# A change to a kernel

A Trainium2 kernel in Tile for eight cores. Each change is traced through the code before it is run; then its result is given, and at the end why.

## The inputs

From the reference program:

~~~python
kernel_name = 'mk_adj_preln_d2_adj_512_130db9'
_drawn_inputs = setup_float32
def setup_float32(seed: int = 0):
    np.random.seed(seed)
    _w = jnp.asarray
    def _rec_inputs():
        import jax
        import jax.numpy as jnp
        _gk = jax.random.key(0)
        x = 7.22e-05 + 1 * jax.random.normal(jax.random.fold_in(_gk, 1), (64, 256, 512), jnp.float32)
        _a = jax.random.bernoulli(jax.random.fold_in(_gk, 2), 0.125, (64, 256, 256))
        _a = jnp.logical_or(_a, jnp.swapaxes(_a, -1, -2))
        _a = jnp.logical_or(_a, jnp.eye(256, dtype=bool))
        _af = _a.astype(jnp.float32)
        _af = _af * jax.random.uniform(jax.random.fold_in(_gk, 3), (64, 256, 256), jnp.float32, 0.05, 1)
        adj = _af
        return x, adj
    x, adj = _rec_inputs()
    def _L0_gnn_setup():
        import jax, jax.numpy as jnp
        import numpy as np
        B, N, D = (8, 2048, 512)
        key = jax.random.key(0)
        ks = jax.random.split(key, 8)
        scale = 0.5 / np.sqrt(D)
        x = jax.random.normal(ks[0], (B, N, D), dtype=jnp.float32)
        adj = jax.random.uniform(ks[1], (B, N, N), dtype=jnp.float32)
        Wq_w = jax.random.normal(ks[2], (D, D), dtype=jnp.float32) * scale
        Wk_w = jax.random.normal(ks[3], (D, D), dtype=jnp.float32) * scale
        Wv_w = jax.random.normal(ks[4], (D, D), dtype=jnp.float32) * scale
        Wq_b = jnp.zeros((D,), dtype=jnp.float32)
        Wk_b = jnp.zeros((D,), dtype=jnp.float32)
        Wv_b = jnp.zeros((D,), dtype=jnp.float32)
        return {'x': x, 'adj': adj, 'Wq_w': Wq_w, 'Wq_b': Wq_b, 'Wk_w': Wk_w, 'Wk_b': Wk_b, 'Wv_w': Wv_w, 'Wv_b': Wv_b}
    _L0_gnn_all = _L0_gnn_setup()
    _L0_gnn_in = {k: v for k, v in _L0_gnn_all.items() if k in ('Wq_w', 'Wq_b', 'Wk_w', 'Wk_b', 'Wv_w', 'Wv_b', )}
    del _L0_gnn_all
    def _L1_gnn_setup():
        import jax, jax.numpy as jnp
        import numpy as np
        EPS = 1e-06
        key = jax.random.key(0)
        k1, k2, k3 = jax.random.split(key, 3)
        B, N, F, O = (8, 4096, 512, 512)
        x = jax.random.normal(k1, (B, N, F), dtype=jnp.float32)
        adj = jax.random.uniform(k2, (B, N, N), dtype=jnp.float32)
        W = jax.random.normal(k3, (O, 2 * F), dtype=jnp.float32) * (1.0 / np.sqrt(2 * F))
        return {'x': x, 'adj': adj, 'W': W}
    _L1_gnn_all = _L1_gnn_setup()
    _L1_gnn_in = {k: v for k, v in _L1_gnn_all.items() if k in ('W', )}
    del _L1_gnn_all
    return {
        "x": x,
        "adj": adj,
        "L0_gnn_Wq_w": _L0_gnn_in["Wq_w"],
        "L0_gnn_Wq_b": _L0_gnn_in["Wq_b"],
        "L0_gnn_Wk_w": _L0_gnn_in["Wk_w"],
        "L0_gnn_Wk_b": _L0_gnn_in["Wk_b"],
        "L0_gnn_Wv_w": _L0_gnn_in["Wv_w"],
        "L0_gnn_Wv_b": _L0_gnn_in["Wv_b"],
        "L1_gnn_W": _L1_gnn_in["W"],
    }
def setup_float32(seed=0):
    import zlib
    import numpy as np
    out = dict(_drawn_inputs(seed))
    spreads = {'L0_gnn_Wq_b': (0.0, 0.1), 'L0_gnn_Wk_b': (0.0, 0.1), 'L0_gnn_Wv_b': (0.0, 0.1)}
    factors = {}
    for name, (base, spread) in spreads.items():
        noise = np.random.default_rng([zlib.crc32(name.encode()), seed]).standard_normal(out[name].shape)
        drawn = base * np.exp(spread * noise) if base else spread * noise
        out[name] = jnp.asarray(drawn.astype(out[name].dtype))
    for name, factor in factors.items():
        out[name] = (out[name] * factor).astype(out[name].dtype)
    return out
def setup_inputs():
    return {k: jnp.asarray(v).astype(jnp.bfloat16) for k, v in setup_float32(0).items()}
~~~

## The kernel

This version passes the check below.

~~~python
import math
from concourse import mybir
from concourse.bass import MemoryType
from concourse.libnrt import (
    PhysicalAddress,
    get_dma_mask_from_physical,
    logical_to_physical_core_id,
)
from concourse.masks import make_identity
BF = mybir.dt.bfloat16
F32 = mybir.dt.float32
ACT = mybir.ActivationFunctionType
ALU = mybir.AluOpType
AX = mybir.AxisListType
NG = 8
LN_SCALE = 2.0**-40
P = 128
def input_shard_spec():
    s = ("core_a", "core_b", "hbm")
    return {"x": (s, None, None), "adj": (s, None, None)}
def kernel(tc, ins, outs):
    nc = tc.nc
    x, adj = ins["x"], ins["adj"]
    out = outs[0]
    groups = [list(range(8))]
    with (
        tc.tile_pool(name="const", bufs=1) as cpool,
        tc.tile_pool(name="inp", bufs=1) as ipool,
        tc.tile_pool(name="work", bufs=2) as wpool,
        tc.tile_pool(name="small", bufs=3) as spool,
        tc.tile_pool(name="mm", bufs=6, space=MemoryType.PSUM) as mpool,
        tc.tile_pool(name="tp", bufs=2, space=MemoryType.PSUM) as tpool,
    ):
        xs = [ipool.tile([P, 2, 512], BF, name=f"x{g}") for g in range(NG)]
        x0h = [xs[0][:, t] for t in range(2)]
        wk = [cpool.tile([P, 1, 512], BF, name=f"wk{i}") for i in range(2)]
        wk.append(wpool.tile([P, 2, 512], BF, tag="hT1", bufs=6, name="wk2"))
        wq = [cpool.tile([P, 1, 512], BF, name=f"wq{i}") for i in range(2)]
        wq.append(wpool.tile([P, 2, 512], BF, tag="hT1", bufs=6, name="wq2"))
        wvT = cpool.tile([P, 4, 512], BF, name="wvT")
        wT = cpool.tile([P, 8, 512], BF, name="wT")
        aTs = cpool.tile([P, 2, NG * 256], BF, name="aTs")
        bq = cpool.tile([P, 4], BF, name="bq")
        bv = cpool.tile([P, 512], BF, name="bv")
        def load_x(eng, g):
            eng.dma_start(out=xs[g][:], in_=x[g].rearrange("(t p) d -> p t d", p=P))
        wqd = ins["L0_gnn_Wq_w"][:, :].rearrange("(c p) d -> p c d", p=P)
        wkd = ins["L0_gnn_Wk_w"][:, :].rearrange("(c p) d -> p c d", p=P)
        E = mybir.EngineType
        with tc.manual_schedule(engines={E.SP, E.Activation}):
            x0d = x[0].rearrange("(t p) d -> p t d", p=P)
            for o in range(4):
                i, u = min(o, 2), o // 3
                nc.scalar.dma_start(out=wk[i][:, u], in_=wkd[:, o])
                nc.sync.dma_start(out=wq[i][:, u], in_=wqd[:, o])
                if o == 0:
                    nc.sync.dma_start(out=x0h[0], in_=x0d[:, 0])
                    nc.scalar.dma_start(out=x0h[1], in_=x0d[:, 1])
            nc.scalar.preload_act_table_set("natural_log_exp_and_others")
            for hf in range(2):
                nc.sync.dma_start_transpose(out=wvT[:, 2 * hf : 2 * hf + 2], in_=ins["L0_gnn_Wv_w"][:, hf * 256 : hf * 256 + 256])
            load_x(nc.sync, 1)
            nc.sync.dma_start(out=bv[:], in_=ins["L0_gnn_Wv_b"][:].rearrange("(o d) -> o d", o=1).to_broadcast([P, 512]))
            nc.sync.dma_start(out=bq[:], in_=ins["L0_gnn_Wq_b"][:].rearrange("(c p) -> p c", p=P),
                                allow_slow_non_contiguous=True)
            load_x(nc.sync, 2)
            nc.sync.dma_start_transpose(out=aTs[:], in_=adj[:].rearrange("g i j -> (g i) j"))
            for g in range(3, NG):
                load_x(nc.sync, g)
        ident = cpool.tile([P, P], BF, name="ident")
        make_identity(nc, ident[:])
        ones = cpool.tile([P, 1], BF, name="ones")
        nc.vector.memset(ones[:], 1.0)
        lnb = cpool.tile([P, 1], F32, name="lnb")
        nc.vector.memset(lnb[:], 1e-5 * LN_SCALE)
        expb = cpool.tile([P, 1], F32, name="expb")
        nc.vector.memset(expb[:], -20.0 * math.log(2.0))
        rounds = [(g, t) for g in range(NG - 2) for t in range(2)]
        recv = [ipool.tile([P, NG - 1, 512], BF, name=f"recv{g}_{t}") for g, t in rounds]
        pieces = [(g, t, ch) for g in range(NG - 2, NG) for t in range(2) for ch in range(2)]
        part = {p: ipool.tile([P, NG, 256], BF, name="part{}_{}_{}".format(*p)) for p in pieces}
        shared = [r[:] for r in recv] + [part[p][:, 1:] for p in pieces]
        osb = xs
        adn = {4: wq[0][:, 0, :], 5: wq[1][:, 0, :], 6: wk[0][:, 0, :], 7: wk[1][:, 0, :]}
        adn = {g: a.rearrange("p (t j) -> p t j", t=2) for g, a in adn.items()}
        def load_adn(g):
            nc.sync.dma_start(out=adn[g], in_=adj[g].rearrange("(t p) j -> p t j", p=P))
        def degrees(g):
            s = st[g]
            for n in ("deg", "rdeg"):
                s[n] = spool.tile([P, 2], F32, tag=n, name=n)
            if g in adn:
                nc.vector.tensor_reduce(out=s["deg"][:], in_=adn[g], op=ALU.add, axis=AX.X)
                nc.vector.tensor_scalar(s["deg"][:], s["deg"][:], 1e-6, None, ALU.max)
            else:
                nc.vector.tensor_scalar(s["deg"][:], s["dps"][:, 2:4], 1e-6, None, ALU.max)
            nc.vector.reciprocal(s["rdeg"][:], s["deg"][:])
        M = cpool.tile([P, 4, 512], BF, name="M")
        cvec = cpool.tile([P, 4], F32, name="cvec")
        st = [{} for _ in range(NG)]
        def aT(g, k, t):
            o = g * 256 + t * P
            return aTs[:, k, o : o + P]
        def rstd_of(mv, tag):
            rstd = spool.tile([P, 2], F32, tag=f"rs{tag}", bufs=2)
            nc.scalar.activation(rstd[:], mv[:, :, 1], ACT.Ln, bias=lnb[:], scale=LN_SCALE)
            nc.scalar.activation(rstd[:], rstd[:], ACT.Exp, bias=expb[:], scale=-0.5)
            return rstd
        def neg_mean(mv, rstd, tag):
            nmr = spool.tile([P, 2], F32, tag=f"nm{tag}", bufs=2)
            nc.vector.scalar_tensor_tensor(nmr[:], mv[:, :, 0], -1.0, rstd[:], ALU.mult, ALU.mult)
            return nmr
        def ln1_bn(g, t):
            s = st[g]
            if t == 0:
                s["sb1"] = spool.tile([P, 2, 6], F32, tag="st1", bufs=2, name="sb1")
                s["mv"] = spool.tile([P, 2, 2], F32, tag="mv1", bufs=2, name="mv1")
            nc.vector.bn_stats(s["sb1"][:, t, :], xs[g][:, t, :])
        def ln1_ag(g):
            for t in range(2):
                nc.vector.bn_aggr(st[g]["mv"][:, t, :], st[g]["sb1"][:, t, :])
        def ln1_rstd(g):
            st[g]["rstd"] = rstd_of(st[g]["mv"], "1")
        def ln1_b(g):
            s = st[g]
            s["nmr"] = neg_mean(s["mv"], s["rstd"], "1")
        def ln1_relu(g, t):
            s = st[g]
            if t == 0:
                s["h"] = wpool.tile([P, 2, 512], BF, tag="h1", name="h1")
            c = slice(t, t + 1)
            nc.scalar.activation(s["h"][:, t, :], xs[g][:, t, :], ACT.Relu, bias=s["nmr"][:, c], scale=s["rstd"][:, c])
        def relu1_dve(g, t):
            s = st[g]
            if "h" not in s:
                s["h"] = wpool.tile([P, 2, 512], BF, tag="h1", name="h1")
            c = slice(t, t + 1)
            h = s["h"][:, t, :]
            nc.vector.tensor_scalar(h, xs[g][:, t, :], s["rstd"][:, c], s["nmr"][:, c], ALU.mult, ALU.add)
            nc.vector.tensor_scalar(h, h, 0.0, None, ALU.max)
        def ln1_c(g):
            ln1_relu(g, 0)
            ln1_relu(g, 1)
        def transpose_h(h, tag, bufs):
            hT = wpool.tile([P, 2, 4, P], BF, tag=f"hT{tag}", bufs=bufs, name=f"hT{tag}")
            ps = tpool.tile([P, 2, 4, P], BF, tag="tp", name="tps")
            for t in range(2):
                for c in range(4):
                    nc.tensor.transpose(ps[:, t, c, :], h[:, t, c * P : (c + 1) * P], ident[:])
            nc.vector.tensor_copy(hT[:], ps[:])
            return hT
        def t1(g):
            st[g]["hT"] = transpose_h(st[g]["h"], "1", 6)
        def t1_halves(g):
            hT = st[g]["hT"] = wpool.tile([P, 2, 4, P], BF, tag="hT1", bufs=6, name="hT1")
            for t in range(2):
                ps = tpool.tile([P, 4, P], BF, tag="tp", name="tps")
                for c in range(4):
                    nc.tensor.transpose(ps[:, c, :], st[g]["h"][:, t, c * P : (c + 1) * P], ident[:])
                nc.vector.tensor_copy(hT[:, t], ps[:])
        def t1_dma(g):
            hT = st[g]["hT"] = wpool.tile([P, 2, 4, P], BF, tag="hT1", bufs=6, name="hT1")
            nc.sync.dma_start_transpose(out=hT[:].rearrange("p t c n -> p (t c) n"), in_=st[g]["h"][:].rearrange("p t d -> p (t d)"))
        def gproj_pe(g, hf):
            hT = st[g]["hT"]
            if hf == 0:
                st[g]["GT"] = wpool.tile([P, 4, 256], BF, tag="GT", name="GT")
            ps = st[g]["pg", hf] = mpool.tile([P, 2, 256], F32, tag="mm", name="pg")
            for e in range(2):
                d2 = hf * 2 + e
                for c in range(4):
                    nc.tensor.matmul(ps[:, e, :], M[:, c, d2 * P : (d2 + 1) * P], hT[:, :, c, :], start=(c == 0), stop=(c == 3))
        def gproj_ev(g, hf):
            for e in range(2):
                gproj_ev1(g, hf * 2 + e)
        def gproj_ev1(g, d2):
            nc.scalar.activation(st[g]["GT"][:, d2, :], st[g]["pg", d2 // 2][:, d2 % 2, :], ACT.Identity, bias=cvec[:, d2 : d2 + 1])
        def gproj(g):
            for hf in range(2):
                gproj_pe(g, hf)
                gproj_ev(g, hf)
        def vproj_pe(g, t):
            hT = st[g]["hT"]
            if t == 0:
                st[g]["V"] = wpool.tile([P, 2, 512], BF, tag="V", name="V")
            ps = st[g]["pv", t] = mpool.tile([P, 512], F32, tag="mm", name="pv")
            for c in range(4):
                nc.tensor.matmul(ps[:], hT[:, t, c, :], wvT[:, c, :], start=(c == 0), stop=(c == 3))
        def vproj_ev(g, t):
            nc.vector.tensor_tensor(st[g]["V"][:, t, :], st[g]["pv", t][:], bv[:], ALU.add)
        def vproj(g):
            for t in range(2):
                vproj_pe(g, t)
                vproj_ev(g, t)
        def scores_pe(g):
            hT, GT = st[g]["hT"], st[g]["GT"]
            ps = st[g]["ps"] = mpool.tile([P, 2, 256], F32, tag="mm", name="ps")
            for t in range(2):
                for c in range(4):
                    nc.tensor.matmul(ps[:, t, :], hT[:, t, c, :], GT[:, c, :], start=(c == 0), stop=(c == 3))
        def scores_ev(g):
            scores_exp(g)
            scores_mul(g)
        def scores_exp(g):
            E_ = st[g]["E"] = wpool.tile([P, 2, 256], BF, tag="E", name="E")
            PT = st[g]["PT"] = wpool.tile([P, 2, 256], BF, tag="PT", name="PT")
            nc.scalar.activation(E_[:], st[g]["ps"][:], ACT.Exp)
        def scores_mul(g):
            E_, PT = st[g]["E"], st[g]["PT"]
            nc.vector.tensor_tensor(PT[:], E_[:], aTs[:, :, g * 256 : (g + 1) * 256], ALU.mult)
        def scores(g):
            scores_pe(g)
            scores_ev(g)
        def attend_pe(g):
            s = st[g]
            PT, V = s["PT"], s["V"]
            dps = s["dps"] = tpool.tile([P, 4], F32, tag="tp", name="dps")
            for n in ("rden", "rs2", "rsd", "nm2"):
                s[n] = spool.tile([P, 2], F32, tag=n, name=n)
            s["sb2"] = spool.tile([P, 2, 6], F32, tag="st2", name="sb2")
            s["mv2"] = spool.tile([P, 2, 2], F32, tag="mv2", name="mv2")
            s["h2"] = wpool.tile([P, 2, 512], BF, tag="h2", name="h2")
            if g not in adn:
                for t in range(2):
                    for k in range(2):
                        nc.tensor.matmul(dps[:, 2 + t : 3 + t], aT(g, k, t), ones[:], start=(k == 0), stop=(k == 1))
            for t in range(2):
                for k in range(2):
                    nc.tensor.matmul(dps[:, t : t + 1], PT[:, k, t * P : (t + 1) * P], ones[:], start=(k == 0), stop=(k == 1))
            s["pa"] = []
            for t in range(2):
                ps = mpool.tile([P, 512], F32, tag="mm", name="pa")
                s["pa"].append(ps)
                for k in range(2):
                    nc.tensor.matmul(ps[:], PT[:, k, t * P : (t + 1) * P], V[:, k, :], start=(k == 0), stop=(k == 1))
        def attend_den(g):
            s = st[g]
            nc.vector.reciprocal(s["rden"][:], s["dps"][:, 0:2])
            if g not in adn:
                degrees(g)
        def x1_of(g, t):
            s = st[g]
            nc.vector.scalar_tensor_tensor(xs[g][:, t, :], s["pa"][t][:], s["rden"][:, t : t + 1], xs[g][:, t, :], ALU.mult, ALU.add)
        def stats2(g, t):
            s = st[g]
            nc.vector.bn_stats(s["sb2"][:, t, :], xs[g][:, t, :])
            nc.vector.bn_aggr(s["mv2"][:, t, :], s["sb2"][:, t, :])
        def rstd2(g, t):
            rs = st[g]["rs2"][:, t : t + 1]
            nc.scalar.activation(rs, st[g]["mv2"][:, t, 1:2], ACT.Ln, bias=lnb[:], scale=LN_SCALE)
            nc.scalar.activation(rs, rs, ACT.Exp, bias=expb[:], scale=-0.5)
        def scales2(g, t):
            s = st[g]
            c = slice(t, t + 1)
            nc.vector.tensor_tensor(s["rsd"][:, c], s["rs2"][:, c], s["deg"][:, c], ALU.mult)
            nc.vector.scalar_tensor_tensor(s["nm2"][:, c], s["mv2"][:, t, 0:1], -1.0, s["rsd"][:, c], ALU.mult, ALU.mult)
        def relu2(g, t, cols=slice(0, 512)):
            s = st[g]
            c = slice(t, t + 1)
            nc.scalar.activation(s["h2"][:, t, cols], xs[g][:, t, cols], ACT.Relu, bias=s["nm2"][:, c], scale=s["rsd"][:, c])
        def relu2_dve(g, t, cols):
            s = st[g]
            c = slice(t, t + 1)
            h = s["h2"][:, t, cols]
            nc.vector.tensor_scalar(h, xs[g][:, t, cols], s["rsd"][:, c], s["nm2"][:, c], ALU.mult, ALU.add)
            nc.vector.tensor_scalar(h, h, 0.0, None, ALU.max)
        def t2_half(g, t):
            s = st[g]
            if t == 0:
                s["h2T"] = wpool.tile([P, 2, 4, P], BF, tag="hT2", name="hT2")
            ps = tpool.tile([P, 4, P], BF, tag="tp", name="tps")
            for c in range(4):
                nc.tensor.transpose(ps[:, c, :], s["h2"][:, t, c * P : (c + 1) * P], ident[:])
            nc.vector.tensor_copy(s["h2T"][:, t], ps[:])
        def t2(g):
            st[g]["h2T"] = transpose_h(st[g]["h2"], "2", 2)
        def ln2_early(g, late=lambda: None, between=lambda: None):
            x1_of(g, 0)
            stats2(g, 0)
            rstd2(g, 0)
            x1_of(g, 1)
            stats2(g, 1)
            rstd2(g, 1)
            scales2(g, 0)
            relu2(g, 0)
            late()
            between()
            scales2(g, 1)
            relu2_dve(g, 1, slice(0, 512))
            t2_dma(g)
        def ln2_late(g):
            x1_of(g, 0)
            stats2(g, 0)
            rstd2(g, 0)
            x1_of(g, 1)
            stats2(g, 1)
            out_relu(g - 1, 0)
            rstd2(g, 1)
            scales2(g, 0)
            relu2(g, 0)
            out_add(g - 1, 0)
            out_relu(g - 1, 1)
            scales2(g, 1)
            relu2(g, 1)
            out_add(g - 1, 1)
        def t2_dma(g):
            hT = st[g]["h2T"] = wpool.tile([P, 2, 4, P], BF, tag="hT2", name="hT2")
            nc.sync.dma_start_transpose(out=hT[:].rearrange("p t c n -> p (t c) n"), in_=st[g]["h2"][:].rearrange("p t d -> p (t d)"))
        def uproj_half(g, t):
            s = st[g]
            if t == 0:
                s["U"] = wpool.tile([P, 2, 512], BF, tag="U", name="U")
            ps = mpool.tile([P, 512], F32, tag="mm", name="pu")
            for c in range(4):
                nc.tensor.matmul(ps[:], s["h2T"][:, t, c, :], wT[:, 4 + c, :], start=(c == 0), stop=(c == 3))
            nc.scalar.activation(s["U"][:, t, :], ps[:], ACT.Copy, scale=s["rdeg"][:, t : t + 1])
        def outp1(g, ts=(0, 1)):
            hT = st[g]["h2T"]
            for t in ts:
                ps = st[g]["po", t] = mpool.tile([P, 512], F32, tag="mm", name="po")
                for c in range(4):
                    nc.tensor.matmul(ps[:], hT[:, t, c, :], wT[:, c, :], start=(c == 0), stop=False)
        def outp2_mm(g, ts=(0, 1)):
            s = st[g]
            for t in ts:
                ps = s["po", t]
                for k in range(2):
                    nc.tensor.matmul(ps[:], aT(g, k, t), s["U"][:, k, :], start=False, stop=(k == 1))
        def out_relu(g, t):
            s = st[g]
            r = s["r", t] = wpool.tile([P, 512], BF, tag="r", name="r")
            nc.scalar.activation(r[:], s["po", t][:], ACT.Relu, scale=s["rdeg"][:, t : t + 1])
        def out_add(g, t):
            nc.vector.tensor_tensor(osb[g][:, t, :], st[g]["r", t][:], xs[g][:, t, :], ALU.add)
        warm = wpool.tile([P, 512], BF, tag="E", name="warm")
        nc.vector.memset(warm[:], 0.0)
        def warm_up(n):
            ps = tpool.tile([P, 512], F32, tag="tp")
            for _ in range(n):
                nc.tensor.matmul(ps[:], warm[:, 0:P], warm[:], start=True, stop=True)
        def agg_weights(g):
            aTd = st[g]["aTd"] = wpool.tile([P, 2, 256], BF, tag="E", name="aTd")
            for k in range(2):
                nc.vector.tensor_scalar(aTd[:, k, :], aTs[:, k, g * 256 : (g + 1) * 256], st[g]["rdeg"][:, k : k + 1], None, ALU.mult)
        def agg(g):
            s = st[g]
            aggT = s["aggT"] = wpool.tile([P, 4, 256], BF, tag="U", name="aggT")
            for hf in range(2):
                ps = mpool.tile([P, 2, 256], F32, tag="mm", name="pagg")
                for e in range(2):
                    c = 2 * hf + e
                    for k in range(2):
                        nc.tensor.matmul(ps[:, e, :], s["h2"][:, k, c * P : (c + 1) * P], s["aTd"][:, k, :], start=(k == 0), stop=(k == 1))
                if not hf:
                    nc.vector.tensor_copy(aggT[:, 2 * hf : 2 * hf + 2, :], ps[:])
                else:
                    nc.scalar.copy(aggT[:, 2 * hf : 2 * hf + 2, :], ps[:])
        def piece_a(g, t, ch):
            s = st[g]
            ps = s["pp", t, ch] = mpool.tile([P, 256], F32, tag="mm", name="pp")
            for c in range(4):
                nc.tensor.matmul(ps[:], s["h2T"][:, t, c, :], wT[:, c, ch * 256 : (ch + 1) * 256], start=(c == 0), stop=False)
        def piece_b(g, t, ch):
            s = st[g]
            for c in range(4):
                nc.tensor.matmul(s["pp", t, ch][:], s["aggT"][:, c, t * P : (t + 1) * P], wT[:, 4 + c, ch * 256 : (ch + 1) * 256],
                                 start=False, stop=(c == 3))
        def piece_relu(g, t, ch):
            s = st[g]
            r = s["r", t, ch] = wpool.tile([P, 256], BF, tag="r", name="rp")
            nc.scalar.activation(r[:], s["pp", t, ch][:], ACT.Relu, scale=s["rdeg"][:, t : t + 1])
        def piece_add(g, t, ch):
            nc.vector.tensor_tensor(part[g, t, ch][:, 0, :], st[g]["r", t, ch][:], xs[g][:, t, ch * 256 : (ch + 1) * 256], ALU.add)
        pms = []
        def weights_m(os, c1s=range(4)):
            if not pms:
                pms.extend(mpool.tile([P, 512], F32, tag="mm", name="pm") for _ in range(4))
            pss = pms
            for o in os:
                for c1 in c1s:
                    nc.tensor.matmul(pss[c1][:], wq[min(o, 2)][:, o // 3, c1 * P : (c1 + 1) * P], wk[min(o, 2)][:, o // 3, :], start=(o == 0), stop=(o == 3))
        def weights_m_evict(c1s):
            for c1 in c1s:
                nc.scalar.copy(M[:, c1, :], pms[c1][:])
        def weights_c():
            ps = tpool.tile([P, 4], F32, tag="tp")
            for c in range(4):
                for o in range(4):
                    nc.tensor.matmul(ps[:, c : c + 1], wk[min(o, 2)][:, o // 3, c * P : (c + 1) * P], bq[:, o : o + 1], start=(o == 0), stop=(o == 3))
            nc.vector.tensor_copy(cvec[:], ps[:])
        def iteration(g, first=None, second=None, before=None):
            scores(g)
            if first is not None:
                ln1_bn(first, 1)
                ln1_ag(first)
            uproj_half(g - 1, 0)
            if before is not None:
                if g == 2:
                    ln1_relu(before, 0)
                else:
                    ln1_relu(before, 1)
                    t1_dma(before)
            if first is not None:
                ln1_rstd(first)
            uproj_half(g - 1, 1)
            if before is not None and g == 2:
                relu1_dve(before, 1)
                t1_dma(before)
            if first is not None:
                ln1_b(first)
                ln1_relu(first, 0)
                if g > 2:
                    ln1_relu(first, 1)
                    t1_dma(first)
            if g == 4:
                degrees(g)
            attend_pe(g)
            attend_den(g)
            outp1(g - 1)
            outp2_mm(g - 1)
            if g < 4:
                ln2_early(g, late=(lambda: (ln1_relu(first, 1), t1_dma(first))) if g == 2 else (lambda: None))
            else:
                ln2_late(g)
            if g == NG - 2:
                agg_weights(g)
            if second is not None:
                ln1_bn(second, 0)
                ln1_bn(second, 1)
                ln1_ag(second)
            gproj(g + 1)
            if g >= 4:
                degrees(g + 1)
            if g < 4:
                out_relu(g - 1, 0)
                out_relu(g - 1, 1)
            if second is not None:
                ln1_rstd(second)
            vproj_pe(g + 1, 0)
            vproj_ev(g + 1, 0)
            if g < 4:
                out_add(g - 1, 0)
            vproj_pe(g + 1, 1)
            vproj_ev(g + 1, 1)
            if second is not None:
                ln1_b(second)
                ln1_relu(second, 0)
            if g >= 4:
                t2(g)
            else:
                out_add(g - 1, 1)
            if g == 2:
                ln1_bn(7, 0)
        with tc.manual_schedule(engines={E.PE, E.DVE, E.Activation}):
            with tc.manual_schedule(engines={E.SP}):
                warm_up(5)
                ln1_bn(0, 0)
                ln1_bn(0, 1)
                ln1_ag(0)
                ln1_rstd(0)
                ln1_b(0)
                h0 = st[0]["h"] = wpool.tile([P, 2, 512], BF, tag="h1", name="h1")
                nm, rs = st[0]["nmr"], st[0]["rstd"]
                nc.scalar.activation(h0[:, 0, :], xs[0][:, 0, :], ACT.Relu, bias=nm[:, 0:1], scale=rs[:, 0:1])
                relu1_dve(0, 1)
                weights_m([0, 1, 2])
                weights_m([3], [0])
                t1_halves(0)
                weights_m([3], [1, 2, 3])
                ln1_bn(1, 0)
                ln1_bn(1, 1)
                ln1_ag(1)
                weights_m_evict([0, 1, 2, 3])
                ln1_rstd(1)
                vproj_pe(0, 0)
                vproj_pe(0, 1)
                weights_c()
                ln1_b(1)
                ln1_relu(1, 0)
                relu1_dve(1, 1)
                ln1_bn(2, 0)
                gproj(0)
                ln1_bn(2, 1)
                ln1_ag(2)
                ln1_rstd(2)
                t1(1)
                vproj_ev(0, 0)
                ln1_b(2)
                vproj_ev(0, 1)
                scores_pe(0)
                scores_ev(0)
                ln1_c(2)
                t1_dma(2)
                nc.sync.dma_start_transpose(out=wT[:], in_=ins["L1_gnn_W"][:, :])
                vproj(1)
                attend_pe(0)
                attend_den(0)
                x1_of(0, 0)
                stats2(0, 0)
                gproj_pe(1, 0)
                gproj_ev(1, 0)
                x1_of(0, 1)
                rstd2(0, 0)
                stats2(0, 1)
                gproj_pe(1, 1)
                gproj_ev(1, 1)
                vproj_pe(2, 0)
                scores_pe(1)
                vproj_pe(2, 1)
                rstd2(0, 1)
                scales2(0, 0)
                vproj_ev(2, 0)
                scales2(0, 1)
                scores_exp(1)
                relu2(0, 0)
                relu2_dve(0, 1, slice(0, 512))
                t2_dma(0)
                scores_mul(1)
                vproj_ev(2, 1)
                attend_pe(1)
                attend_den(1)
                gproj_pe(2, 0)
                gproj_pe(2, 1)
                x1_of(1, 0)
                stats2(1, 0)
                rstd2(1, 0)
                gproj_ev1(2, 0)
                gproj_ev1(2, 1)
                x1_of(1, 1)
                stats2(1, 1)
                gproj_ev1(2, 2)
                rstd2(1, 1)
                scales2(1, 0)
                relu2(1, 0)
                ln1_bn(3, 0)
                scales2(1, 1)
                relu2_dve(1, 1, slice(0, 512))
                t2_dma(1)
                gproj_ev1(2, 3)
                ln1_bn(3, 1)
                ln1_ag(3)
                uproj_half(0, 0)
                uproj_half(0, 1)
                ln1_rstd(3)
                ln1_b(3)
                ln1_relu(3, 0)
                relu1_dve(3, 1)
                t1_dma(3)
                for g in adn:
                    load_adn(g)
            ln1_bn(4, 0)
            ln1_bn(4, 1)
            ln1_ag(4)
            outp1(0)
            outp2_mm(0)
            out_relu(0, 0)
            out_add(0, 0)
            out_relu(0, 1)
            out_add(0, 1)
            ln1_rstd(4)
            ln1_b(4)
            ln1_bn(5, 0)
            iteration(2, 5, 6, before=4)
            iteration(3, 7, before=6)
            mark = recv[0][:, 0, 0:2]
            for src in (wvT[:, 0, 0:2], wT[:, 0, 0:2], aTs[:, 0, 0:2], st[0]["U"][:, 0, 0:2]):
                nc.gpsimd.tensor_copy(mark, src)
            with tc.collective(replica_groups=groups, shared_outs=shared, sems=len(rounds) + len(pieces)) as cc:
                for g in range(4, NG - 1):
                    iteration(g)
                b, c = NG - 2, NG - 1
                scores(c)
                agg(b)
                b0, b1, b2, b3 = pieces[:4]
                c0, c1, c2, c3 = pieces[4:]
                attend_pe(c)
                attend_den(c)
                piece_a(*b0)
                piece_b(*b0)
                piece_a(*b1)
                piece_b(*b1)
                x1_of(c, 0)
                stats2(c, 0)
                piece_relu(*b0)
                rstd2(c, 0)
                x1_of(c, 1)
                piece_add(*b0)
                scales2(c, 0)
                stats2(c, 1)
                piece_relu(*b1)
                relu2(c, 0)
                rstd2(c, 1)
                piece_add(*b1)
                agg_weights(c)
                piece_a(*b2)
                piece_b(*b2)
                piece_relu(*b2)
                piece_a(*b3)
                t2_half(c, 0)
                scales2(c, 1)
                relu2_dve(c, 1, slice(256, 512))
                relu2(c, 1, slice(0, 256))
                piece_add(*b2)
                piece_b(*b3)
                piece_a(*c0)
                piece_relu(*b3)
                t2_half(c, 1)
                piece_add(*b3)
                agg(c)
                piece_a(*c1)
                for p in (c0, c1):
                    piece_b(*p)
                    piece_relu(*p)
                    piece_add(*p)
                for p in (c2, c3):
                    piece_a(*p)
                    piece_b(*p)
                    piece_relu(*p)
                    piece_add(*p)
                for arm in tc.SwitchCoreId([mybir.EngineType.Pool, mybir.EngineType.SP], n=256):
                    rank = arm.logical % 8
                    if rank == 0:
                        total = 0
                        for r in range(1, 8):
                            peer = logical_to_physical_core_id(arm.logical + r, arm.node_id_4, trn_type="TRN2")
                            total += bin(get_dma_mask_from_physical(peer, arm.pa.phys)).count("1")
                        cc.wait_entry_barrier(synchronizes=shared)
                        og = out[:].rearrange("(r g) (t p) d -> g t p r d", g=NG, p=P)
                        for i, (g, t) in enumerate(rounds):
                            nc.sync.dma_start(out=og[g, t][:, 0], in_=osb[g][:, t, :])
                            cc.wait_inc(cc.sems[i], total, acquire=[recv[i][:]])
                            nc.sync.dma_start(out=og[g, t][:, 1:], in_=recv[i][:])
                        for i, p in enumerate(pieces):
                            g, t, ch = p
                            cc.wait_inc(cc.sems[len(rounds) + i], total, acquire=[part[p][:, 1:]])
                            nc.sync.dma_start(out=og[g, t][:, :, ch * 256 : (ch + 1) * 256], in_=part[p][:])
                    else:
                        dst = logical_to_physical_core_id(arm.logical - rank, arm.node_id_4, trn_type="TRN2")
                        pa = PhysicalAddress.from_phys(dst, node_id=arm.node_id_4)
                        mask = get_dma_mask_from_physical(arm.pa.phys, dst)
                        sends = [(recv[i][:, rank - 1], osb[g][:, t], i) for i, (g, t) in enumerate(rounds)]
                        sends += [(part[p][:, rank], part[p][:, 0], len(rounds) + i) for i, p in enumerate(pieces)]
                        for to, frm, i in sends:
                            cc.remote_dma(to, frm, remote_sem=cc.sems[i], pid=pa.pnc, routing_id=pa.rid, dma_engine_mask=mask)
~~~

## The check

Each version is built for the chip and then run in the instruction-level simulator with its race detector on. The run must end, and the outputs must be finite and agree with the reference within bounds. A version can fail by a data race, a semaphore race, a deadlock, NaN or inf, wrong values, a read of memory that it has not written, or a refusal by the build. The simulator fills memory that was never written with NaN and refuses most reads of bytes that still belong to an earlier tile. Tile gives a tile its slot at its first write; tiles of one tag take their slots in the order in which the code first writes them, while other ready work may be reordered; a deadlock over slots is found when the kernel is built. The race detector takes semaphore waits and drains, with what follows from them, as order. Queue order serves between TensorE's matmuls and transposes, except in the row-tile case below; on another engine it does not order a compute instruction's write after an earlier compute instruction's read, whatever the distance. It also counts as data races, when nothing orders them, two engines on one PSUM bank and 32-partition quadrant, reads included; two matmuls from different row tiles of one tiling mode into one bank and quadrant; and two Pool instructions in which different Q7 cores both read or both write the same 16 partitions, the cores being counted from each operand's start partition. A wait on an engine's compute instruction covers its earlier compute instructions. Most reads of SBUF or PSUM bytes last written under another tensor's name are refused, padding included.

## Change 1, to the kernel above

~~~diff
--- before.py
+++ after.py
@@ -126,7 +126,7 @@
             s["nmr"] = neg_mean(s["mv"], s["rstd"], "1")
         def ln1_relu(g, t):
             s = st[g]
-            if t == 0:
+            if "h" not in s:
                 s["h"] = wpool.tile([P, 2, 512], BF, tag="h1", name="h1")
             c = slice(t, t + 1)
             nc.scalar.activation(s["h"][:, t, :], xs[g][:, t, :], ACT.Relu, bias=s["nmr"][:, c], scale=s["rstd"][:, c])
@@ -233,9 +233,10 @@
                 s["pa"].append(ps)
                 for k in range(2):
                     nc.tensor.matmul(ps[:], PT[:, k, t * P : (t + 1) * P], V[:, k, :], start=(k == 0), stop=(k == 1))
+        def attend_rden(g):
+            nc.vector.reciprocal(st[g]["rden"][:], st[g]["dps"][:, 0:2])
         def attend_den(g):
-            s = st[g]
-            nc.vector.reciprocal(s["rden"][:], s["dps"][:, 0:2])
+            attend_rden(g)
             if g not in adn:
                 degrees(g)
         def x1_of(g, t):
@@ -274,20 +275,6 @@
             nc.vector.tensor_copy(s["h2T"][:, t], ps[:])
         def t2(g):
             st[g]["h2T"] = transpose_h(st[g]["h2"], "2", 2)
-        def ln2_early(g, late=lambda: None, between=lambda: None):
-            x1_of(g, 0)
-            stats2(g, 0)
-            rstd2(g, 0)
-            x1_of(g, 1)
-            stats2(g, 1)
-            rstd2(g, 1)
-            scales2(g, 0)
-            relu2(g, 0)
-            late()
-            between()
-            scales2(g, 1)
-            relu2_dve(g, 1, slice(0, 512))
-            t2_dma(g)
         def ln2_late(g):
             x1_of(g, 0)
             stats2(g, 0)
@@ -388,69 +375,72 @@
                 for o in range(4):
                     nc.tensor.matmul(ps[:, c : c + 1], wk[min(o, 2)][:, o // 3, c * P : (c + 1) * P], bq[:, o : o + 1], start=(o == 0), stop=(o == 3))
             nc.vector.tensor_copy(cvec[:], ps[:])
-        def iteration(g, first=None, second=None, before=None):
+        def iteration_early(g, before, first, second=None):
             scores(g)
-            if first is not None:
-                ln1_bn(first, 1)
-                ln1_ag(first)
             uproj_half(g - 1, 0)
-            if before is not None:
-                if g == 2:
-                    ln1_relu(before, 0)
-                else:
-                    ln1_relu(before, 1)
-                    t1_dma(before)
-            if first is not None:
-                ln1_rstd(first)
+            relu1_dve(before, 1)
+            ln1_relu(before, 0)
+            t1_dma(before)
             uproj_half(g - 1, 1)
-            if before is not None and g == 2:
-                relu1_dve(before, 1)
-                t1_dma(before)
-            if first is not None:
-                ln1_b(first)
-                ln1_relu(first, 0)
-                if g > 2:
-                    ln1_relu(first, 1)
-                    t1_dma(first)
+            ln1_bn(first, 1)
+            ln1_ag(first)
+            ln1_rstd(first)
+            attend_pe(g)
+            attend_rden(g)
+            outp1(g - 1)
+            outp2_mm(g - 1)
+            x1_of(g, 0)
+            stats2(g, 0)
+            rstd2(g, 0)
+            degrees(g)
+            x1_of(g, 1)
+            stats2(g, 1)
+            rstd2(g, 1)
+            scales2(g, 0)
+            relu2(g, 0)
+            ln1_b(first)
+            scales2(g, 1)
+            relu2_dve(g, 1, slice(0, 512))
+            t2_dma(g)
+            relu1_dve(first, 1)
+            ln1_relu(first, 0)
+            t1_dma(first)
+            if second is not None:
+                ln1_bn(second, 0)
+                ln1_bn(second, 1)
+                ln1_ag(second)
+            gproj(g + 1)
+            out_relu(g - 1, 0)
+            out_relu(g - 1, 1)
+            if second is not None:
+                ln1_rstd(second)
+            vproj_pe(g + 1, 0)
+            vproj_ev(g + 1, 0)
+            out_add(g - 1, 0)
+            vproj_pe(g + 1, 1)
+            vproj_ev(g + 1, 1)
+            if second is not None:
+                ln1_b(second)
+            out_add(g - 1, 1)
+            if second is not None:
+                ln1_bn(7, 0)
+        def iteration(g):
+            scores(g)
+            uproj_half(g - 1, 0)
+            uproj_half(g - 1, 1)
             if g == 4:
                 degrees(g)
             attend_pe(g)
             attend_den(g)
             outp1(g - 1)
             outp2_mm(g - 1)
-            if g < 4:
-                ln2_early(g, late=(lambda: (ln1_relu(first, 1), t1_dma(first))) if g == 2 else (lambda: None))
-            else:
-                ln2_late(g)
+            ln2_late(g)
             if g == NG - 2:
                 agg_weights(g)
-            if second is not None:
-                ln1_bn(second, 0)
-                ln1_bn(second, 1)
-                ln1_ag(second)
             gproj(g + 1)
-            if g >= 4:
-                degrees(g + 1)
-            if g < 4:
-                out_relu(g - 1, 0)
-                out_relu(g - 1, 1)
-            if second is not None:
-                ln1_rstd(second)
-            vproj_pe(g + 1, 0)
-            vproj_ev(g + 1, 0)
-            if g < 4:
-                out_add(g - 1, 0)
-            vproj_pe(g + 1, 1)
-            vproj_ev(g + 1, 1)
-            if second is not None:
-                ln1_b(second)
-                ln1_relu(second, 0)
-            if g >= 4:
-                t2(g)
-            else:
-                out_add(g - 1, 1)
-            if g == 2:
-                ln1_bn(7, 0)
+            degrees(g + 1)
+            vproj(g + 1)
+            t2(g)
         with tc.manual_schedule(engines={E.PE, E.DVE, E.Activation}):
             with tc.manual_schedule(engines={E.SP}):
                 warm_up(5)
@@ -560,8 +550,8 @@
             ln1_rstd(4)
             ln1_b(4)
             ln1_bn(5, 0)
-            iteration(2, 5, 6, before=4)
-            iteration(3, 7, before=6)
+            iteration_early(2, 4, 5, 6)
+            iteration_early(3, 6, 7)
             mark = recv[0][:, 0, 0:2]
             for src in (wvT[:, 0, 0:2], wT[:, 0, 0:2], aTs[:, 0, 0:2], st[0]["U"][:, 0, 0:2]):
                 nc.gpsimd.tensor_copy(mark, src)
~~~

### Trace

1. Hunks in order.
 - `ln1_relu`: creates `s["h"]` (tag h1, default 2 slots) when the key is absent instead of when t == 0.
 - `attend_den` is split into `attend_rden` (rden from dps[:, 0:2]) plus `degrees` (dps[:, 2:4]).
 - `ln2_early` is deleted.
 - `iteration` becomes `iteration_early` for g = 2, 3 and a short `iteration` for g ≥ 4. This moves the LN1 work of graphs 4 to 7, and it touches tags st1, mv1, rs1, nm1, h1, hT1, deg, rdeg, tp and mm.
 - The two call sites change.

2. Does the new creation test leave some graph with no h, or with two? Graph 0 sets `st[0]["h"]` by hand and then calls `relu1_dve(0, 1)`. Graphs 1, 2 and 3 call `ln1_relu(g, 0)` first, so the tile is created there. Graphs 4 to 7 now call `relu1_dve(g, 1)` first, whose own `if "h" not in s` creates it; `ln1_relu(g, 0)` then finds the key and writes half 0. Each graph gets one tile, both halves are written, and `t1_dma(g)` follows both writers. The key test was needed, because with `t == 0` the second call would have replaced the tile and lost half 1.

3. Names used by surviving code: `ln2_early` was called only in the old `iteration`. The later `attend_pe(c)`, `attend_den(c)` still resolve, and `attend_den(7)` skips degrees because 7 is in adn. No dangling name is left.

4. Is every LN1 stage of graphs 4 to 7 still run once and in order? Before the calls come bn(4,0), bn(4,1), ag(4), rstd(4), b(4) and bn(5,0).
 - `iteration_early(2, 4, 5, 6)` runs both relus of 4 and t1_dma(4); bn(5,1), ag(5), rstd(5), b(5), both relus of 5 and t1_dma(5); bn, ag, rstd and b of 6; finally `ln1_bn(7, 0)`.
 - `iteration_early(3, 6, 7)` runs the relus of 6 and t1_dma(6); bn(7,1), ag(7), rstd(7), b(7), the relus of 7 and t1_dma(7).
 All stages occur exactly once. hT4 exists before gproj(4) in iteration 3, and hT5 before gproj(5) in iteration 4.

5. Two-slot tags, with DVE and ACT held to the written order.
 - st1: sb1(6) takes sb1(4)'s slot and sb1(7) takes sb1(5)'s; ag(5) precedes bn(7,0).
 - mv1: mv(7) takes mv(5)'s slot, whose last reader b(5) is in the earlier iteration.
 - rs1: rstd(6) needs relus 4 done, which stand at the top of iteration 2; rstd(7) needs relus 5, also in iteration 2.
 - nm1: nm(6) follows nm(4) and nm(7) follows nm(5), with the same readers.
 - h1: h4 waits on t1_dma(2), h5 on t1_dma(3), h6 on t1_dma(4), h7 on t1_dma(5).
 Every awaited reader stands earlier in the code, so none of these waits points forward.

6. hT1 has six slots: wk2, wq2, hT0, hT1, hT2, hT3. hT4 and hT5 take the slots of wk2 and wq2, last read by weights_m and weights_c. hT6 takes hT0's, last read by scores_pe(0); hT7 takes hT1's, last read by scores_pe(1). hT2 tag: h2T(2) takes h2T(0)'s slot, done after outp1(0); h2T(3) takes h2T(1)'s, done after outp1(1) in iteration 2; t2(4) takes h2T(2)'s, done after outp1(2) in iteration 3. All are earlier.

7. Can DVE and ACT wait on each other in iteration 2? ACT order: exp(2), U(1) half 0, relu(4,0), U(1) half 1, rstd(5), rstd2(2,0), rstd2(2,1), relu2(2,0), relu(5,0), four gproj evictions of 3, out_relu(1,0), out_relu(1,1), rstd(6). DVE order: mul(2), relu(4,1), bn(5,1), ag(5), rden, x1(2,0), stats2, degrees(2), x1(2,1), stats2, scales2(2,0), b(5), scales2(2,1), relu2_dve, relu(5,1), bn and ag of 6, vproj_ev(3,0), out_add(1,0), vproj_ev(3,1), b(6), out_add(1,1), bn(7,0).
 - rstd(5) needs ag(5), which needs only the multiply and relu(4,1) ahead of it.
 - scales2(2,0) needs rstd2(2,0) and deg; relu2(2,0) needs scales2(2,0).
 - relu(5,0) needs b(5), which needs rstd(5).
 - out_add(1,0) needs out_relu(1,0), and nothing in front of that on ACT needs a later DVE instruction.
 No cycle appears. In iteration 3 the `second` lines drop out and the rest keeps that form.

8. PE and the six mm slots. Allocations per trip: ps, pu, pu, pa, pa, po, po, pg, pg, pv, pv. po(1) waits for ps (exp); pg waits for the two pu (ACT copies); pv waits for the two pa (x1_of). The next trip's first tiles take the slots freed by the gproj evictions, by out_relu(g-1, 0) and (g-1, 1), and by vproj_ev. Each awaited eviction precedes, on its engine, anything that needs the waiting matmul. The PE order is the same as before the change.

9. Delayed degrees: dps now stays alive until `degrees(g)` after rstd2(g,0). tp has two slots, and between attend_pe(2) and attend_pe(3) no other tp tile is written because t1 and t2 go by DMA. deg is written before its first reader, scales2(g,0); rdeg is first read by uproj_half(g) in the next trip. rdeg(3) reuses rdeg(0), whose last reader is out_relu(0,1), already past; rdeg(5) reuses rdeg(2), last read in iteration 3. dps fills its own PSUM bank, so a late DVE read meets no PE write to pa or po.

10. Iteration for g = 4, 5, 6: scores, two uproj, degrees(4) once, attend, outp, ln2_late, agg_weights at 6, gproj, degrees(g+1), vproj, t2. `vproj(g + 1)` expands to pe, ev, pe, ev as before. out_relu(3) and out_add(3) remain inside ln2_late(4), and out_relu(2), out_add(2) are in iteration_early(3), so osb[2] and osb[3] are complete.

11. Is moving half 1 to DVE legal and accurate? `tensor_scalar(h, xs, rstd, nmr, mult, add)` has two fp32 [P,1] scalars of one dtype, as the Trainium skill's VectorE page requires, and all operands start at partition 0. The max at 0 comes second, with at most one additional bf16 rounding. The values match ACT's Relu to bf16 accuracy.

12. Is there a race between the halves of h, or between transposes? DVE and ACT write disjoint halves. The slot's earlier reader is a DMA that both must follow, and dependency tracking by tile access covers each writer. The crossbar transposes t1_dma and t2_dma are all issued from `nc.sync`, one stream, so the DMA page's two-stream corruption does not apply. r has two slots: out_relu(2,0) waits for out_add(1,0), earlier on DVE.

13. The mark copy of `st[0]["U"]` keeps U(0)'s slot until GpSimd reads it; uproj_half(2) in iteration 3 then waits for that copy. The copy needs only early data, and neither its place nor the U order moved.

14. Weighing: no fault was found. The riskiest new access is the DVE-first write of h4 to h7 followed by ACT's write through `ln1_relu`; it closes at `if "h" not in s:`. The second is the late dps read, closed by the absence of other tp tiles between attends. The forecast is a pass, with some doubt left for slot scheduling.

Verdict before the run: it passes the check (chance of passing: 90 in 100).

### Result

The version passed the check.

## Why change 1 passed

A near version read memory that it had not written, or went out of bounds:

~~~text
concourse.bass_interp.WorkerFailure: Worker process crashed during simulation: 1 (exit code 1), 2 (exit code 1), 3 (exit code 1), 4 (exit code 1), 5 (exit code 1), 6 (exit code 1), 7 (exit code 1), 8 (exit code 1)
Worker 1 raised RuntimeError: Attempt to read data for sbuf tensor h1_633 (id: 119) accessed memory that's potentially conflicting with
- h1_565 (line 130, id: 105)
(The other workers' errors are in this exception's `raised`, and on stderr.)
~~~

From that version to this one:

~~~diff
--- before.py
+++ after.py
@@ -127,5 +127,5 @@
         def ln1_relu(g, t):
             s = st[g]
-            if t == 0:
+            if "h" not in s:
                 s["h"] = wpool.tile([P, 2, 512], BF, tag="h1", name="h1")
             c = slice(t, t + 1)
~~~

The easiest place to break is the new order in `iteration_early`: `relu1_dve(before, 1)` now runs ahead of `ln1_relu(before, 0)`, and likewise for `first`. For graphs 4 to 7 `relu1_dve` therefore creates the h1 tile and writes half 1. `ln1_relu(g, 0)` must write half 0 into that same tile, and `if "h" not in s:` makes it do so.

The near version differs only there. With `if t == 0:` the second call creates another h1 tile and replaces `s["h"]`, so that tile gets half 0 only. `t1_dma` reads `st[g]["h"][:]` whole, half 1 included, and those bytes still belong to an earlier tile. The message says so: a read of h1_633 conflicts with h1_565. The pair is likely graph 4's second tile over graph 3's. The tag has two slots, so graph 4's two tiles take the slots of h2 and h3, and h3 was created in `ln1_relu`.

The deciding rule is the check's, and the message shows a case of it: most reads of bytes last written under another tile are refused, the one in `t1_dma` included. In the earlier passing kernel `if t == 0:` was safe, because for graphs 1 to 7 `ln1_relu(g, 0)` ran first.

On a chip. No chip run of this version is shown, and a pass in the simulator leaves that open.

The trace in hindsight. The forecast was right. Step 2 decided it: it saw that `relu1_dve` now comes first for graphs 4 to 7 and that the old test "would have replaced the tile and lost half 1", which is the near version's failure.

Step 7 is false in "which needs only the multiply and relu(4,1) ahead of it": bn(5,1) also stands ahead of ag(5) on DVE, and ag(5) reads its output; no cycle follows.

The other counts recompute: eleven mm tiles a trip over six slots, three rdeg slots, two h1 slots. Step 13 rests on Tile holding U(0)'s slot for a reader written later. The pass settles the doubt about slot scheduling in this build.

To carry over. When a change reorders helpers that share a lazily created tile, check that whichever helper runs first creates it and that the later one does not create it again, as a test for `t == 0` does when half 0 comes second; a second tile leaves a whole-tile reader with an unwritten half.
